# A change to a kernel

A Trainium2 kernel in raw Bass. Each change is traced through the code before it is run; then its result is given, and at the end why.

## The inputs

From the reference program:

~~~python
kernel_name = 'mk_xattn_ffn_d1_seqx_r8_8a40aa'
~~~

The reference program's inputs, by name, type and shape:

~~~text
x: float32 [4, 256, 128]
ctx_768: float32 [4, 256, 96]
L0_xattn_q_w: float32 [128, 128]
L0_xattn_q_b: float32 [128]
L0_xattn_kv_w: float32 [96, 256]
L0_xattn_kv_b: float32 [256]
L0_xattn_proj_w: float32 [128, 128]
L0_xattn_proj_b: float32 [128]
L0_ffn_ln1_w: float32 [128]
L0_ffn_ln2_w: float32 [128]
L0_ffn_Wq: float32 [128, 128]
L0_ffn_bq: float32 [128]
L0_ffn_Wk: float32 [128, 32]
L0_ffn_bk: float32 [32]
L0_ffn_Wv: float32 [128, 32]
L0_ffn_bv: float32 [32]
L0_ffn_qn_w: float32 [8]
L0_ffn_kn_w: float32 [8]
L0_ffn_Wg: float32 [8, 8]
L0_ffn_bg: float32 [8]
L0_ffn_Wo: float32 [128, 128]
L0_ffn_bo: float32 [128]
L0_ffn_Wr: float32 [128, 8]
L0_ffn_br: float32 [8]
L0_ffn_W1: float32 [8, 128, 512]
L0_ffn_b1: float32 [8, 512]
L0_ffn_W2: float32 [8, 256, 128]
L0_ffn_b2: float32 [8, 128]
~~~

## The kernel

This version passes the check below. Parts that the changes do not touch are left out, as marked.

~~~python
import numpy as np
import concourse.bass as bass
from concourse import mybir
from contextlib import ExitStack
B, T, C = 4, 256, 128
CD = 96
H, HD = 16, 8
G = 4
E, HID = 8, 256
P = 128
TT = T // P
NT = B * TT
QKV = C + 2 * G * HD
NPART = 3
ROWS = NPART * NPART * HD
KROWS = 96
RING = 3
PRING = 4
UNITS, BEATS = 4, 8
# ... lines 20 to 33 left out
def tuned(nc, x, ctxT, cols, rows, wq, wk, wv, wp, wqkv, wg, wo, wr, w1, w2, bias, ident, tri, rope,
# ... lines 35 to 39 left out
    with ctx:
# ... lines 41 to 59 left out
        IDB = sb("IDB", [P, P], bf16)
# ... lines 61 to 84 left out
        QA = [sb(f"QA{i}", [KROWS, H, T], bf16) for i in range(RING)]
        KA = [sb(f"KA{i}", [KROWS, H, T], bf16) for i in range(RING)]
        VA = [sb(f"VA{i}", [P, TT, H, 32]) for i in range(RING)]
        VB = [sb(f"VB{i}", [P, TT, G, 32]) for i in range(RING)]
        NEGM = sb("NEGM", [P, TT, H])
        MHL = sb("MHL", [P, 2, H, TT], bf16)
        MTS = sb("MTS", [2 * TT * H, P], bf16)
# ... lines 92 to 102 left out
        NH2 = H + G
# ... lines 104 to 145 left out
        MS = ps("MS", 512)
        MSB = MS[:, :].bitcast(bf16)
# ... lines 148 to 150 left out
        ld = {k: sem(f"ld_{k}") for k in ("x0", "x1", "ctx", "cols", "rows", "id", "wqk", "wv", "wp", "wqkv",
                                          "tri", "rope", "wg", "wo", "wr", "w1", "w2", "bias", "rev", "num", "pad")}
        cst = sem("constants_ready")
# ... lines 154 to 165 left out
        mx_taken = sem("mx_taken")
        mhl = sem("mhl")
        m_t = sem("m_t")
        mts = sem("mts")
        m_rows = [sem(f"m_rows{i}") for i in range(RING)]
# ... lines 171 to 183 left out
        stacked = [sem(f"stacked{i}") for i in range(RING)]
        o_sb = sem("o_sb")
        o_t = sem("o_t")
        on = sem("on")
        on_t = sem("on_t")
        ont = sem("ont")
        pj = sem("pj")
# ... lines 191 to 193 left out
        hz = sem("hz")
        hz_t = sem("hz_t")
# ... lines 196 to 201 left out
        qn_t = sem("qn_t")
# ... lines 203 to 209 left out
        h2 = sem("h2")
        h2_t = sem("h2_t")
# ... lines 212 to 220 left out
        ids = sem("ids")
        idx = sem("idx")
        gathered = [sem(f"gathered{j}") for j in range(ET)]
        tr_ps = sem("tr_ps")
        hj = sem("hj")
        u_ps = sem("u_ps")
        tj = sem("tj")
        aj = sem("aj")
        ta_ps = sem("ta_ps")
        at_sb = sem("at_sb")
        y_ps = sem("y_ps")
        done = sem("done")
        scattered = sem("scattered")
        block = ctx.enter_context(nc.Block())
        NE = 2 * B
# ... lines 236 to 253 stand in the diff
                    return g
            return None
        def expert_steps(k, i):
            now = BEATS * k + i
            if now < LAST:
                return [(g, now - START[g]) for g in range(GROUPS) if -1 <= now - START[g] < ET + 3]
            return [(g, s) for g in range(GROUPS) for s in range(-1, ET + 3) if START[g] + s >= LAST]
        def rows_of(n, lo, hi):
            if n < ET:
                return GR[:, n, lo:hi]
            j = n - ET
            return EX[j // 4][:, 2 * C * (j % 4) + lo:2 * C * (j % 4) + hi]
        def has_tile(j):
            return 0 <= j < ET
        def nbanks(e):
            return 16 if e < B else 12
# ... lines 270 to 277 left out
        def banks_before(e):
            return sum(nbanks(i) for i in range(e))
        def ring_uses(e, per=1):
            return (e // RING + 1) * per
        @block.sync
        def _(sp):
# ... lines 284 to 289 left out
            for i in range(RING):
                sp.dma_start(KA[i][ROWS:KROWS, :, :].rearrange("p h t -> p (h t)").bitcast(fp32),
                             ones_row.broadcast_to([KROWS - ROWS, H * T // 2])).then_inc(ld["pad"], 16)
                sp.dma_start(QA[i][ROWS:KROWS, :, :].rearrange("p h t -> p (h t)").bitcast(fp32),
                             zero_row.broadcast_to([KROWS - ROWS, H * T // 2])).then_inc(ld["pad"], 16)
            def stack(e):
                nk = H if e < B else G
# ... lines 297 to 302 left out
                if e >= RING:
                    sp.wait_ge(scores, BEATS * (e - RING + 1))
                sp.wait_ge(q_out, 16 * NPART * (e + 1))
                sp.dma_start(QA[e % RING][0:ROWS, :, :].rearrange("p h t -> p (h t)"),
                             q_rows[e].rearrange("i j (d h) t -> (i j d) (h t)", h=H)).then_inc(stacked[e % RING], 16)
                sp.wait_ge(k_out, 16 * NPART * (e + 1))
                sp.dma_start(KA[e % RING][0:ROWS, 0:nk, :].rearrange("p h t -> p (h t)"),
                             k_e.rearrange("i j (d h) t -> (i j d) (h t)", h=nk)).then_inc(stacked[e % RING], 16)
            for k in range(SLOTS):
                if has(k, B):
                    stack(k)
                if B <= k < NE:
                    stack(k)
            for b in range(B):
                sp.wait_ge(h2, b + 1)
# ... lines 318 to 324 left out
        def _(pool):
            n = [0]
            def link(ins):
                n[0] += 1
                ins.then_inc(pool_step, 1)
                pool.wait_ge(pool_step, n[0])
# ... lines 331 to 335 left out
            pool.tensor_scalar(QBS[:, :], COL[:, C_QB:C_QB + 1], SCALE, None, ALU.mult).then_inc(cst, 1)
            pool.tensor_scalar(QNS[:, :], COL[:, C_QN:C_QN + 1], SCALE, None, ALU.mult).then_inc(cst, 1)
            pool.tensor_scalar(BGH[:, :], COL[:, C_BG:C_BG + 1], 0.5, None, ALU.mult).then_inc(cst, 1)
# ... lines 339 to 344 left out
            def split_rest(e):
                pool.wait_ge(part1, e + 1)
                pool.tensor_tensor(R1[:, :, :], QKF[:, :, :], PT[:, 0, :, :], ALU.subtract).then_inc(rest1, 1)
                pool.wait_ge(rest1, e + 1)
                pool.wait_ge(part2, e + 1)
                pool.tensor_tensor(PT[:, 2, :, :], R1[:, :, :], PT[:, 1, :, :], ALU.subtract).then_inc(part3, 1)
            ln1_rstd(0)
            pool.wait_ge(ld["id"], 16)
            pool.tensor_copy(IDB[:, :], ID[:, :]).then_inc(cst, 1)
            nv = 0
            for i in range(RING):
                for V_, nh in ((VA[i], H), (VB[i], G)):
# ... lines 357 to 362 left out
            for j in range(4):
                pool.tensor_copy(TRIB[:, j, :], TRI[:, :]).then_inc(cst, 1)
# ... lines 365 to 371 left out
            def bias_parts():
# ... lines 373 to 376 left out
                link(pool.tensor_tensor(BF[:, :], BF[:, :], BPT[:, 0, :], ALU.subtract))
                link(pool.tensor_copy(BPT[:, 1, :], BF[:, :]))
                link(pool.tensor_tensor(BPT[:, 2, :], BF[:, :], BPT[:, 1, :], ALU.subtract))
                for c in range(NPART):
                    pool.dma_start(BROW[c:c + 1, :], BPT[:, c, :]).then_inc(bias_rows, 16)
            def ln2_rstd(b):
                pool.wait_ge(mv2, b + 1)
                if b:
                    pool.wait_ge(hz, b)
# ... lines 386 to 390 left out
                for t in range(TT):
                    link(pool.tensor_scalar(Z[:, t, :], X1[:, TT * b + t, :],
                                            MV2[:, t, 0:1], SM2[:, 2, t:t + 1], ALU.subtract, ALU.mult))
# ... lines 394 to 396 left out
            def head_squares(b):
# ... lines 398 to 402 left out
                if b >= RING:
                    pool.wait_ge(pv, BEATS * (B + b - RING + 1))
                for s in range(2):
                    pool.tensor_copy(
                        VB[b % RING][:, :, :, 8 * s:8 * s + 8].rearrange("p k (r s) c -> p k r s c", s=2)[:, :, :, s, :],
                        QKVS[:, :, NH2 * HD:QKV].rearrange("p k (r s c) -> p k r s c", s=2, c=HD)[:, :, :, s, :])\
                        .then_inc(vb, 1)
            def rms3(b):
                pool.wait_ge(ss3, b + 1)
                if b:
                    pool.wait_ge(h2, b)
                rsqrt(SS3[:, 1, :], SS3[:, 0, :], TT, 1.0 / C, 1e-6).then_inc(rstd3, 1)
            def causal(e, i):
                u, kt = i // 2, i % 2
                w = T if kt == 0 else P
                g = BEATS * e + i
                pool.wait_ge(probs, g + 1)
                v = EX[g % PRING][:, 0:4 * w].rearrange("p (j t) -> p j t", j=4)[:, :, 0:P]
                pool.affine_select(out=v, in_=v, pattern=[[0, 4], [1, P]], compare_op=ALU.is_ge, fill=0.0,
                                   base=0, channel_multiplier=-1).then_inc(masked, 1)
# ... lines 423 to 427 left out
            def gather(g, j):
                if j == 0:
                    pool.wait_ge(idx, g + 1)
                    if g:
                        pool.wait_ge(pv, BEATS * NE)
                    for b in range(B * g // GROUPS, B * (g + 1) // GROUPS):
                        pool.wait_ge(h_stored[b], 16)
                pool.indirect_dma_start(rows_of(ET * g + j, 0, 2 * C), None, h_rows[g],
                                        bass.IndirectOffsetOnAxis(IDX[g][:, 0, j:j + 1], 0))\
                    .then_inc(gathered[j], 16)
            def scatter(g, j):
                pool.wait_ge(done, ET * g + j + 1)
                pool.indirect_dma_start(out, bass.IndirectOffsetOnAxis(IDX[g][:, 1, j:j + 1], 0),
                                        rows_of(ET * g + j, C, 2 * C), None, bounds_check=B * T - 1, oob_is_err=False)\
                    .then_inc(scattered, 16)
            for k in range(SLOTS):
# ... lines 444 to 451 stand in the diff
                    if i == 1 and has(k, B) and k:
                        split_rest(k)
                    b = at("qn_t", k, i)
                    if b is not None:
                        split_rest(b + 4)
                    b = at("pj", k, i)
                    if b is not None:
                        ln2_rstd(b)
                    b = at("wo", k, i)
                    if b is not None:
                        pool.wait_ge(xp, b + 1)
                        pool.tensor_tensor(HR[:, TT * b:TT * b + TT, 1, :], X1[:, TT * b:TT * b + TT, :],
                                           XP[:, :, :], ALU.add).then_inc(rr, 1)
                        rms3(b)
                    if k == 2 and i == 4:
                        bias_parts()
                    for g in range(GROUPS):
                        n0 = BEATS * k + i - ROUTE[g] - GATHER_LAG
# ... lines 470 to 481 left out
        def _(act):
            n = [0]
            def link(ins):
                n[0] += 1
                ins.then_inc(act_step, 1)
                act.wait_ge(act_step, n[0])
# ... lines 488 to 495 left out
            act.dma_start(WO[:, :], wo).then_inc(ld["wo"], 16)
# ... lines 497 to 502 left out
            def split(e):
# ... lines 504 to 507 left out
                act.activation(PT[:, 0, :, :], QKF[:, :, :], ACT.Copy).then_inc(part1, 1)
                act.wait_ge(rest1, e + 1)
                act.activation(PT[:, 1, :, :], R1[:, :, :], ACT.Copy).then_inc(part2, 1)
            def expert_step(g, s):
                if has_tile(s + 1):
                    n = ET * g + s + 1
                    act.wait_ge(tr_ps, n + 1)
                    if n >= 2:
                        act.wait_ge(u_ps, n - 1)
                    act.activation(HJ[n % 2][:, :], TRJ, ACT.Copy, scale=COL[:, C_LN2:C_LN2 + 1])\
                        .then_inc(hj, 1)
                if has_tile(s):
                    n = ET * g + s
                    act.wait_ge(u_ps, n + 1)
                    if n >= 2:
                        act.wait_ge(aj, n - 1)
                    act.activation(TJ[n % 2][:, :], U[n % 2][:, HID:2 * HID], ACT.Tanh, scale=0.5).then_inc(tj, 1)
            def qkf_free(e):
                if e:
                    act.wait_ge(rest1, e)
# ... lines 528 to 537 stand in the diff
                        act.activation(EX[g % PRING][:, 0:w], S[g % 2][:, 0:w], ACT.Exp).then_inc(probs, 1)
                    if i == 0 and has(k, B):
                        act.wait_ge(xn_t, k + 1)
                        if k:
                            act.wait_ge(qk_ps, k)
                        act.activation(XNT[:, :], MS[:, 0:T], ACT.Copy).then_inc(xnt, 1)
                    if i == 1 and has(k, B):
                        act.wait_ge(qk_ps, k + 1)
                        act.wait_ge(cst, 1)
                        act.wait_ge(ld["cols"], 16)
                        qkf_free(k)
                        act.activation(QKF[:, 0, :], MS[:, 0:T], ACT.Identity, bias=QBS[:, :], scale=SCALE)
                        act.activation(QKF[:, 1, :], MS[:, T:2 * T], ACT.Identity,
                                       bias=COL[:, C_KB:C_KB + 1]).then_inc(qkf, 1)
                        split(k)
                    b = at("hz_t", k, i)
                    if b is not None:
                        act.wait_ge(hz_t, b + 1)
                        if b:
                            act.wait_ge(qkv_ps, b)
                        act.activation(HT[:, :], MS[:, 0:T], ACT.Copy, scale=COL[:, C_LN1:C_LN1 + 1]).then_inc(ht, 1)
                    b = at("qn_t", k, i)
                    if b is not None:
                        act.wait_ge(qn_t, b + 1)
                        qkf_free(b + 4)
                        act.activation(QKF[:, 0, :], MS[:, 0:T], ACT.Copy, scale=QNS[:, :])
                        act.activation(QKF[0:G * HD, 1, :], MS[0:G * HD, T:2 * T], ACT.Copy,
                                       scale=COL[0:G * HD, C_KN:C_KN + 1]).then_inc(qkf, 1)
                        split(b + 4)
                    b = at("wo", k, i)
                    if b is not None:
# ... lines 569 to 575 left out
                    b = at("h2_t", k, i)
                    if b is not None:
                        act.wait_ge(h2_t, b + 1)
                        if b:
                            act.wait_ge(lg_ps, b)
                        act.activation(H2T[:, :], MS[:, 0:T], ACT.Copy,
                                       scale=COL[:, C_LN2:C_LN2 + 1]).then_inc(h2t, 1)
                    b = at("o_sb", k, i)
                    if b is not None:
                        act.wait_ge(pv, BEATS * (b + 1))
                        if b:
                            act.wait_ge(o_t, b)
                        act.activation(OS[:, :], O[:, :], ACT.Copy).then_inc(o_sb, 1)
                    b = at("on_t", k, i)
                    if b is not None:
                        act.wait_ge(on_t, b + 1)
                        if 3 < k <= 7:
                            act.wait_ge(pj, b)
                        elif k > 7:
                            act.wait_ge(gated, b - 4)
                            act.wait_ge(gate_ps, b - 4)
                        act.activation(ONT[:, :], MS[:, 0:T], ACT.Copy).then_inc(ont, 1)
                    b = at("gate", k, i)
                    if b is not None:
                        act.wait_ge(gate_ps, b + 1)
                        if b:
# ... lines 602 to 617 stand in the diff
                expert_step(g, s)
        @block.vector
        def _(dve):
            n = [0]
            def link(ins):
                n[0] += 1
                ins.then_inc(dve_step, 1)
                dve.wait_ge(dve_step, n[0])
            def statistics(src, st, mv):
                for t in range(TT):
                    last = dve.bn_stats(st[:, t, :], src[:, t, :])
                link(last)
                for t in range(TT):
                    last = dve.bn_aggr(mv[:, t, :], st[:, t, :])
                return last
            def maxima(e, k):
                heads, q, w = bank_of(e, k)
                g = banks_before(e) + k
                if k == 0 and e:
                    dve.wait_ge(mhl, e)
                dve.wait_ge(mx_scores, g + 1)
# ... lines 639 to 644 stand in the diff
                dve.wait_ge(ld["rows"], 16)
                if b >= RING:
                    dve.wait_ge(pv, BEATS * (b - RING + 1))
                for s in range(2):
                    for t in range(TT):
                        last = dve.tensor_tensor(
                            VA[b % RING][:, t, :, 8 * s:8 * s + 8]
                            .rearrange("p (r s j) c -> p r s j c", s=2, j=4)[:, :, s, :, :],
                            MS[:, C * t:C * t + C].rearrange("p (r s j c) -> p r s j c", s=2, j=4, c=HD)[:, :, s, :, :],
                            ROW[:, R_VB:R_VB + C].rearrange("p (r s j c) -> p r s j c", s=2, j=4, c=HD)[:, :, s, :, :],
                            ALU.add)
                last.then_inc(va, 1)
            def total(out_, in_):
                return dve.tensor_reduce(out=out_, in_=in_, axis=AX.X, op=ALU.add)
            def route(g):
                oh_ = OH[:, GT_ * g:GT_ * g + GT_, :]
# ... lines 661 to 686 left out
                dve.tensor_tensor(SLOT[:, 2, :], SLOT[:, 0, :], SLOT[:, 1, :], ALU.subtract)
# ... lines 688 to 713 left out
                    n = ET * g + s - 1
                    dve.wait_ge(ta_ps, n + 1)
                    if n >= 2:
                        dve.wait_ge(y_ps, n - 1)
                    dve.tensor_copy(AT[n % 2][:, :], TA).then_inc(at_sb, 1)
                if has_tile(s - 2):
                    n = ET * g + s - 2
                    dve.wait_ge(y_ps, n + 1)
                    dve.scalar_tensor_tensor(rows_of(n, C, 2 * C), Y, 0.5, rows_of(n, C, 2 * C),
                                             ALU.mult, ALU.add).then_inc(done, 1)
            for k in range(SLOTS):
                for i in range(BEATS):
                    if i == 0 and has(k, B):
                        b = k
                        dve.wait_ge(ld["x1" if b else "x0"], 16)
# ... lines 729 to 737 stand in the diff
                        if b:
                            dve.wait_ge(xn_t, b)
                        for t in range(TT):
                            last = dve.tensor_scalar(XN[:, t, :], X[:, TT * b + t, :], MV1[:, t, 0:1],
                                                     SM1[:, 0, t:t + 1], ALU.subtract, ALU.mult)
                        last.then_inc(xn, 1)
                    if i == 3 and has(k, B):
                        values(k)
                    b = at("qkv", k, i)
                    if b is not None:
                        dve.wait_ge(qkv_ps, b + 1)
                        if b:
                            dve.wait_ge(sq, b)
                            dve.wait_ge(vb, 2 * b)
                        dve.tensor_tensor(QKVS[:, :, :], MS[:, 0:TT * QKV].rearrange("p (t c) -> p t c", t=TT),
                                          ROW[:, None, R_BQKV:R_BQKV + QKV].broadcast_to([P, TT, QKV]), ALU.add)                            .then_inc(qkvs, 1)
                        dve.wait_ge(qkvs, b + 1)
                        dve.wait_ge(ld["rope"], 16)
                        qk = QKVS[:, :, 0:NH2 * HD].rearrange("p t (c h) -> p t c h", c=HD)
                        hh = HD // 2
                        dve.tensor_tensor(ROT[:, :, :, :], qk,
                                          ROPE[:, :, 0, :, None].broadcast_to([P, TT, HD, NH2]), ALU.mult)
                        dve.tensor_tensor(ROTS[:, :, 0:hh, :], qk[:, :, hh:HD, :],
                                          ROPE[:, :, 1, 0:hh, None].broadcast_to([P, TT, hh, NH2]), ALU.mult)
# ... lines 762 to 767 stand in the diff
                        dve.wait_ge(ssq, b + 1)
                        link(dve.tensor_scalar(SSQ[:, :], SSQ[:, :], 1.0 / HD, 1e-6, ALU.mult, ALU.add))
                        link(dve.tensor_scalar(RQ[:, :].bitcast(i32), SSQ[:, :].bitcast(i32), 1, None,
                                               ALU.logical_shift_right))
                        link(dve.tensor_scalar(RQ[:, :].bitcast(i32), RQ[:, :].bitcast(i32), -1.0, float(0x5F3759DF),
                                               ALU.mult, ALU.add))
                        for _ in range(NEWTON):
                            link(dve.scalar_tensor_tensor(RT[:, :], RQ[:, :], -0.5, RQ[:, :], ALU.mult, ALU.mult))
                            link(dve.tensor_tensor(RT[:, :], RT[:, :], SSQ[:, :], ALU.mult))
                            link(dve.scalar_tensor_tensor(RQ[:, :], RT[:, :], 1.5, RQ[:, :], ALU.add, ALU.mult))
                        if b:
                            dve.wait_ge(qn_t, b)
                        rq_ = RQ[:, :].rearrange("p (t h) -> p t h", t=TT)
                        dve.tensor_tensor(QN[:, :, 0:C].rearrange("p t (c h) -> p t c h", c=HD), ROT[:, :, :, 0:H],
                                          rq_[:, :, None, 0:H].broadcast_to([P, TT, HD, H]), ALU.mult)
                        dve.tensor_tensor(QN[:, :, C:C + G * HD].rearrange("p t (c h) -> p t c h", c=HD),
                                          ROT[:, :, :, H:NH2],
                                          rq_[:, :, None, H:NH2].broadcast_to([P, TT, HD, G]), ALU.mult).then_inc(qn, 1)
                    b = at("wo", k, i)
                    if b is not None:
                        dve.wait_ge(wo_ps, b + 1)
                        dve.wait_ge(z_ready, b + 1)
                        if b:
                            dve.wait_ge(h2, b)
# ... lines 792 to 795 left out
                    b = at("h2", k, i)
                    if b is not None:
# ... lines 798 to 800 left out
                        last.then_inc(h2, 1)
                    b = at("router", k, i)
                    if b is not None:
# ... lines 804 to 815 left out
                    b = at("o_t", k, i)
                    if b is not None:
                        dve.wait_ge(o_t, b + 1)
                        if b:
                            dve.wait_ge(on_t, b)
                        v = MS[:, :].rearrange("p (a c) -> p a c", c=32)
                        link(dve.reciprocal(RC[:, :, :], v[:, :, 16:18]))
                        dve.tensor_tensor(ON[:, :, :].rearrange("p a (s c) -> p a s c", s=2),
                                          v[:, :, 0:16].rearrange("p a (s c) -> p a s c", s=2),
                                          RC[:, :, :, None].broadcast_to([P, 16, 2, HD]), ALU.mult).then_inc(on, 1)
                    b = at("pj", k, i)
                    if b is not None:
                        dve.wait_ge(pj, b + 1)
                        dve.wait_ge(xb_ready, 1)
                        if b:
                            dve.wait_ge(z_ready, b)
                        dve.tensor_tensor(X1[:, TT * b:TT * b + TT, :],
                                          MS[:, 0:T].rearrange("p (t c) -> p t c", t=TT),
                                          XB[:, TT * b:TT * b + TT, :], ALU.add).then_inc(x1, 1)
                        dve.wait_ge(x1, b + 1)
                        link(statistics(X1[:, TT * b:TT * b + TT, :], ST2, MV2))
                        var = MV2[:, :, 1]
# ... lines 838 to 843 stand in the diff
                        for t in range(TT):
                            last = dve.tensor_scalar(HZ[:, t, :], X1[:, TT * b + t, :], MV2[:, t, 0:1],
                                                     SM2[:, 3, t:t + 1], ALU.subtract, ALU.mult)
                        last.then_inc(hz, 1)
                    b = at("gate", k, i)
                    if b is not None:
                        dve.wait_ge(th, b + 1)
# ... lines 851 to 863 stand in the diff
                    g = routing(k, i, 2)
                    if g is not None:
                        indices(g)
                    for g, s in expert_steps(k, i):
                        expert_step(g, s)
            for g, s in expert_steps(SLOTS, 0):
                expert_step(g, s)
        @block.tensor
        def _(pe):
            last_reader = [None]
            def take_misc(reader, count):
                if last_reader[0]:
                    pe.wait_ge(*last_reader[0])
                last_reader[0] = (reader, count)
            def mm(out_, lhsT, rhs, start=True, stop=True, **kw):
                return nc.tensor.matmul(out_, lhsT, rhs, start=start, stop=stop, **kw)
# ... lines 880 to 883 left out
            def score_beat(e, i):
                u, kt = i // 2, i % 2
                g = BEATS * e + i
                if i == 0:
                    pe.wait_ge(m_rows[e % RING], 32 * ring_uses(e))
                    if e == B:
                        pe.wait_ge(ld["tri"], 16)
                if g >= 2:
                    pe.wait_ge(probs, g - 1)
                qa, ka = QA[e % RING], KA[e % RING]
                for j in range(4):
                    if e < B:
                        last = mm(S[g % 2][:, T * j:T * j + T], ka[:, 4 * u + j, P * kt:P * kt + P], qa[:, 4 * u + j, :])
                    elif kt == 0:
                        if j % 2 == 0:
                            last = mm(S[g % 2][:, T * j:T * j + 2 * T], ka[:, u, 0:P],
                                      qa[:, 4 * u + j:4 * u + j + 2, :])
                    elif j == 0:
                        last = mm(S[g % 2][:, 0:4 * P], ka[:, u, P:T], qa[:, 4 * u:4 * u + 4, P:T])
                last.then_inc(scores, 1)
            def max_bank(e, k):
                heads, q, w = bank_of(e, k)
                g = banks_before(e) + k
                if k == 0:
                    pe.wait_ge(stacked[e % RING], 32 * ring_uses(e))
                    if e == 0:
                        pe.wait_ge(ld["pad"], 32 * RING)
                if g >= 2:
                    pe.wait_ge(mx_taken, g - 1)
                qa, ka, m = QA[e % RING], KA[e % RING], MX[g % 2]
                causal = e >= B
                for n_, h in enumerate(heads):
                    last = mm(m[:, w * n_:w * n_ + w], qa[:, h, P * q:P * q + P], ka[:, h if e < B else h // 4, 0:w],
                              stop=not causal, skip_group_check=causal, start=not causal or n_ == 0)
                if causal:
                    if e == B and k == 0:
                        pe.wait_ge(cst, 8)
                    nh = len(heads)
                    last = mm(m[:, 0:nh * w].rearrange("p (h t) -> p h t", t=w)[:, :, w - P:w], IDB[:, :],
                              TRIB[:, 0:nh, :], start=False, skip_group_check=True)
                last.then_inc(mx_scores, 1)
            def pv_beat(e, i):
                u, kt = i // 2, i % 2
                g = BEATS * e + i
                r, s = u // 2, u % 2
                if i == 0:
                    if e < B:
                        pe.wait_ge(va, e + 1)
                    else:
                        pe.wait_ge(vb, 2 * (e - B + 1))
                    if e:
                        pe.wait_ge(o_sb, e)
                if e < B:
                    pe.wait_ge(probs, g + 1)
                else:
                    pe.wait_ge(masked, g - BEATS * B + 1)
                w, q0 = (T, 0) if e < B or kt == 0 else (P, P)
                for j in range(4):
                    V_ = VA[e % RING][:, kt, 4 * u + j, :] if e < B else VB[(e - B) % RING][:, kt, u, :]
                    last = mm(O[32 * j:32 * j + 32, T * r + q0:T * r + q0 + w], V_,
                              EX[g % PRING][:, w * j:w * j + w], start=s == 0 and kt == 0, stop=s == 1 and kt == 1,
                              tile_position=(0, 32 * j), skip_group_check=True)
                last.then_inc(pv, 1)
            def rank_tokens(g):
                if g == 0:
                    pe.wait_ge(route_cst, 2)
                    pe.wait_ge(mx_taken, banks_before(NE))
# ... lines 951 to 979 left out
            def expert_step(g, s):
                if s == -1:
                    load_expert(g, 0)
                    load_expert(g, 1)
                    if g == 0:
# ... lines 985 to 987 left out
                        pe.wait_ge(probs, BEATS * NE)
# ... lines 989 to 1008 left out
                        pe.wait_ge(at_sb, n)
                    for c in range(2):
                        last = nc.tensor.transpose(TA[:, P * c:P * c + P], AJ[n % 2][:, P * c:P * c + P],
                                                   ID[:, :])
                    last.then_inc(ta_ps, 1)
                if has_tile(s - 2):
                    n = ET * g + s - 2
                    pe.wait_ge(at_sb, n + 1)
                    if n:
                        pe.wait_ge(done, n)
                    else:
                        pe.wait_ge(o_sb, NE)
                    mm(Y, ONEB[0:KROWS, :], BROW[:, bass.ds(expert[n] * BIAS + 2 * HID, C)], stop=False)
                    for c in range(2):
                        last = mm(Y, AT[n % 2][:, P * c:P * c + P],
                                  W2F[:, bass.ds(expert[n] * (2 * C) + C * c, C)], start=False, stop=c == 1)
# ... lines 1025 to 1040 stand in the diff
                        take_misc(xnt, k + 1)
                        pe.wait_ge(xn, k + 1)
                        transposes(xn_t, XN)
                    if i == 1 and has(k, B):
                        if k == 0:
                            pe.wait_ge(ld["wqk"], 32)
                            pe.wait_ge(ld["ctx"], 16)
                        take_misc(qkf, k + 1)
                        mm(MS[:, 0:T], WQ[:, :], XNT[:, :])
                        mm(MS[:, T:2 * T], WK[:, :], CT[:, T * k:T * k + T]).then_inc(qk_ps, 1)
                    if i == 3 and has(k, B):
                        if k == 0:
                            pe.wait_ge(ld["wv"], 16)
                        take_misc(va, k + 1)
                        for t in range(TT):
                            last = mm(MS[:, C * t:C * t + C], CT[:, T * k + P * t:T * k + P * t + P], WV[:, :])
                        last.then_inc(v_ps, 1)
                    b = at("hz_t", k, i)
                    if b is not None:
                        take_misc(ht, b + 1)
                        pe.wait_ge(hz, b + 1)
                        transposes(hz_t, HZ)
                    b = at("qkv", k, i)
                    if b is not None:
                        if k == 4:
                            pe.wait_ge(ld["wqkv"], 16)
                        take_misc(qkvs, b + 1)
# ... lines 1068 to 1070 left out
                    b = at("qn_t", k, i)
                    if b is not None:
                        take_misc(qkf, k + 1)
# ... lines 1074 to 1078 left out
                        last.then_inc(qn_t, 1)
                    b = at("wo", k, i)
                    if b is not None:
                        take_misc(xp, b + 1)
                        pe.wait_ge(gated, b + 1)
                        if b == 0:
                            pe.wait_ge(ld["wo"], 16)
# ... lines 1086 to 1088 left out
                    b = at("h2_t", k, i)
                    if b is not None:
                        take_misc(h2t, b + 1)
                        pe.wait_ge(h2, b + 1)
                        transposes(h2_t, HR[:, TT * b:TT * b + TT, 0, :])
                    b = at("router", k, i)
                    if b is not None:
                        if b == 0:
                            pe.wait_ge(ld["wr"], 16)
                        take_misc(oh, b + 1)
# ... lines 1099 to 1102 left out
                    b = at("o_t", k, i)
                    if b is not None:
                        take_misc(on, b + 1)
                        pe.wait_ge(o_sb, b + 1)
# ... lines 1107 to 1110 left out
                        last.then_inc(o_t, 1)
                    b = at("on_t", k, i)
                    if b is not None:
                        take_misc(ont, b + 1)
                        pe.wait_ge(on, b + 1)
                        for t in range(TT):
                            last = nc.tensor.transpose(MS[:, P * t:P * t + P],
                                                       ON[:, 8 * t:8 * t + 8, :].rearrange("p a c -> p (a c)"), ID[:, :])
                        last.then_inc(on_t, 1)
                    b = at("pj", k, i)
                    if b is not None:
                        if k == 3:
                            pe.wait_ge(ld["wp"], 16)
                        take_misc(x1, b + 1)
                        pe.wait_ge(ont, b + 1)
                        for t in range(TT):
                            last = mm(MS[:, C * t:C * t + C], ONT[:, P * t:P * t + P], WP[:, :])
                        last.then_inc(pj, 1)
                    b = at("gate", k, i)
                    if b is not None:
                        if k == 7:
                            pe.wait_ge(ld["wg"], 16)
# ... lines 1133 to 1145 stand in the diff
                    g = routing(k, i, 1)
                    if g is not None:
                        name_slots(g)
                    for g, s in expert_steps(k, i):
                        expert_step(g, s)
            for g, s in expert_steps(SLOTS, 0):
                expert_step(g, s)
_INS = ("x", "ctxT", "cols", "rows", "wq", "wk", "wv", "wp", "wqkv", "wg", "wo", "wr", "w1", "w2", "bias",
        "ident", "tri", "rope", "revs", "numbers", "ones_row", "zero_row")
def rope_table():
    inv = (1.0 / 10000.0 ** (np.arange(0, HD, 2, dtype=np.float32) / HD)).astype(np.float32)
    f = np.arange(T, dtype=np.float32)[:, None] * inv[None, :]
    c, s = np.cos(f).astype(np.float32), np.sin(f).astype(np.float32)
    return np.stack([np.concatenate([c, c], 1), np.concatenate([-s, s], 1)], 1)
def layout(x, ctx_768, L0_xattn_q_w, L0_xattn_q_b, L0_xattn_kv_w, L0_xattn_kv_b, L0_xattn_proj_w,
           L0_xattn_proj_b, L0_ffn_ln1_w, L0_ffn_ln2_w, L0_ffn_Wq, L0_ffn_bq, L0_ffn_Wk, L0_ffn_bk,
# ... lines 1162 to 1178 left out
    cols[:, C_QN] = np.repeat(L0_ffn_qn_w, H)
    cols[:G * HD, C_KN] = np.repeat(L0_ffn_kn_w, G)
    cols[:, C_BG] = np.tile(L0_ffn_bg, H)
# ... lines 1182 to 1185 left out
    for h in range(H):
        wg[HD * h:HD * h + HD, HD * h:HD * h + HD] = L0_ffn_Wg
    ii = np.arange(P)
    d = {
# ... lines 1190 to 1195 left out
        "wg": wg, "wo": by_quadrant(L0_ffn_Wo), "wr": L0_ffn_Wr,
# ... lines 1197 to 1204 left out
        "ones_row": np.full((1, H * T // 2), 0x3F803F80, np.uint32).view(f),
        "zero_row": np.zeros((1, H * T // 2), f),
    }
    return {k: np.ascontiguousarray(v) for k, v in d.items()}
def program(nc, shapes):
    aps = [nc.dram_tensor(f"in_{k}", s, d, kind="ExternalInput").ap() for k, s, d in shapes]
    bf16 = mybir.dt.bfloat16
    q_rows = nc.dram_tensor("q_rows", [2 * B, NPART, NPART, H * HD, T], bf16, kind="Internal").ap()
    k_rows = nc.dram_tensor("k_rows", [B, NPART, NPART, H * HD, T], bf16, kind="Internal").ap()
# ... lines 1214 to 1226 left out
~~~

## The check

Each version is built for the chip and then run in the instruction-level simulator with its race detector on. The run must end, and the outputs must be finite and agree with the reference within bounds. A version can fail by a data race, a semaphore race, a deadlock, NaN or inf, wrong values, a read of memory that it has not written, or a refusal by the build. The simulator fills memory that was never written with NaN and refuses most reads of bytes that still belong to an earlier tile.

## Change 1, to the kernel above

~~~diff
--- before.py
+++ after.py
@@ -236,18 +236,27 @@
         SLOTS = NE + 4
         def has(i, n=NE):
             return 0 <= i < n
-        AT1 = {"pj": 4, "hz_t": 6, "qkv": 7, "qn_t": 10}
-        AT2 = {"gate": 4, "wo": 6, "h2": 7, "h2_t": 8, "router": 9}
-        BOTH = {"o_sb": 1, "o_t": 2, "on_t": 3}
+        AT1 = {"pj": 6, "hz": 7, "hz_t": 8, "qkv": 9, "norms": 10, "qn_t": 11}
+        AT2 = {"gate": 6, "wo": 8, "h2": 9, "h2_t": 10, "router": 11}
+        BOTH = {"o_sb": 3, "o_t": 4, "on_t": 5}
         def at(step, k, i):
             for table, first, n in ((AT1, 0, B), (AT2, B, B), (BOTH, 0, NE)):
                 if step in table:
                     b, beat = divmod(BEATS * (k - 3 - first) + i - table[step], BEATS)
                     return b if beat == 0 and has(b, n) else None
-        ROUTE = (9 * BEATS + 3, 11 * BEATS + 2)
-        START = (10 * BEATS, 11 * BEATS + 5)
+        ROUTE = (9 * BEATS + 4, 11 * BEATS + 4)
+        START = (10 * BEATS + 3, 11 * BEATS + 8)
         GATHER_LAG = 3
         LAST = SLOTS * BEATS
+        LAG = 2
+        def attention_at(k, i, behind=0):
+            g = BEATS * (k - 2) + i - LAG - behind
+            return divmod(g, BEATS) if 0 <= g < BEATS * NE else None
+        def banks_at(k, i):
+            if not has(k - 1):
+                return ()
+            n = nbanks(k - 1)
+            return range(n * i // BEATS, n * (i + 1) // BEATS)
         def routing(k, i, lag=0):
             for g in range(GROUPS):
                 if BEATS * k + i == ROUTE[g] + lag:
@@ -444,8 +453,9 @@
                 for i in range(BEATS):
                     if i == 0 and has(k, B) and k:
                         ln1_rstd(k)
-                    if B <= k - 2 < NE:
-                        causal(k - 2, i)
+                    now = attention_at(k, i)
+                    if now and now[0] >= B:
+                        causal(*now)
                     b = at("qkv", k, i)
                     if b is not None:
                         head_squares(b)
@@ -528,10 +538,10 @@
                     act.wait_ge(part1, e)
             for k in range(SLOTS):
                 for i in range(BEATS):
-                    if has(k - 2):
-                        e = k - 2
-                        g = BEATS * e + i
-                        w = 4 * T if e < B or i % 2 == 0 else 4 * P
+                    if attention_at(k, i):
+                        e, beat = attention_at(k, i)
+                        g = BEATS * e + beat
+                        w = 4 * T if e < B or beat % 2 == 0 else 4 * P
                         act.wait_ge(scores, g + 1)
                         if g >= PRING:
                             act.wait_ge(pv, g - PRING + 1)
@@ -602,16 +612,17 @@
                             act.wait_ge(gated, b)
                             act.wait_ge(ss3, b)
                         act.activation(TH[:, :], MS[:, 0:T], ACT.Tanh, bias=BGH[:, :], scale=0.5).then_inc(th, 1)
-                    if i == 6 and has(k - 1):
-                        act.wait_ge(m_t, k)
-                        if k > 1:
-                            act.wait_ge(m_rows[(k - 2) % RING], 32 * ring_uses(k - 2))
+                    if i == 0 and has(k - 2):
+                        e = k - 2
+                        act.wait_ge(m_t, e + 1)
+                        if e:
+                            act.wait_ge(m_rows[(e - 1) % RING], 32 * ring_uses(e - 1))
                         act.activation(MTS[:, :], MSB[0:2 * TT * H, 0:P], ACT.Copy).then_inc(mts, 1)
-                        act.wait_ge(mts, k)
+                        act.wait_ge(mts, e + 1)
                         for part in range(2):
                             r = ROWS + part
-                            act.dma_start(QA[(k - 1) % RING][r:r + 1, :, :].rearrange("p h (q t) -> p (h q) t", q=TT),
-                                          MTS[part * TT * H:(part + 1) * TT * H, :]).then_inc(m_rows[(k - 1) % RING], 16)
+                            act.dma_start(QA[e % RING][r:r + 1, :, :].rearrange("p h (q t) -> p (h q) t", q=TT),
+                                          MTS[part * TT * H:(part + 1) * TT * H, :]).then_inc(m_rows[e % RING], 16)
                     for g, s in expert_steps(k, i):
                         expert_step(g, s)
             for g, s in expert_steps(SLOTS, 0):
@@ -639,6 +650,13 @@
                 dve.tensor_reduce(out=NEGM[:, q, heads[0]:heads[-1] + 1],
                                   in_=MX[g % 2][:, 0:len(heads) * w].rearrange("p (h t) -> p h t", t=w),
                                   axis=AX.X, op=ALU.max, negate=True).then_inc(mx_taken, 1)
+            def minus_maxima(e):
+                dve.wait_ge(mx_taken, banks_before(e + 1))
+                if e:
+                    dve.wait_ge(m_t, e)
+                link(dve.tensor_copy(MHL[:, 0, :, :], NEGM[:, :, :].rearrange("p q h -> p h q")))
+                dve.tensor_tensor(MHL[:, 1, :, :], NEGM[:, :, :].rearrange("p q h -> p h q"), MHL[:, 0, :, :],
+                                  ALU.subtract).then_inc(mhl, 1)
             def values(b):
                 dve.wait_ge(v_ps, b + 1)
                 dve.wait_ge(va_zero, 4 * (b % RING) + 2)
@@ -729,9 +747,10 @@
                         if b:
                             dve.wait_ge(rstd1, b)
                         statistics(X[:, TT * b:TT * b + TT, :], ST, MV1).then_inc(mv1, 1)
-                    if has(k - 1):
-                        for kk in range(3 * i, min(3 * i + 3, nbanks(k - 1))):
-                            maxima(k - 1, kk)
+                    if i == 0 and has(k - 2):
+                        minus_maxima(k - 2)
+                    for kk in banks_at(k, i):
+                        maxima(k - 1, kk)
                     if i == 0 and has(k, B):
                         b = k
                         dve.wait_ge(rstd1, b + 1)
@@ -762,6 +781,8 @@
                         link(dve.tensor_tensor(ROTS[:, :, hh:HD, :], qk[:, :, 0:hh, :],
                                                ROPE[:, :, 1, hh:HD, None].broadcast_to([P, TT, hh, NH2]), ALU.mult))
                         link(dve.tensor_tensor(ROT[:, :, :, :], ROT[:, :, :, :], ROTS[:, :, :, :], ALU.add))
+                    b = at("norms", k, i)
+                    if b is not None:
                         dve.wait_ge(sq, b + 1)
                         dve.tensor_reduce(out=SSQ[:, :], in_=SQ[:, :, :].rearrange("p t (c h) -> p t h c", c=HD),
                                           axis=AX.X, op=ALU.add).then_inc(ssq, 1)
@@ -838,6 +859,8 @@
                         link(dve.tensor_scalar(SM2[:, 1, :], var, 1e-5, 1e-6, ALU.add, ALU.mult))
                         dve.tensor_scalar(SM2[:, 0, :], var, 1e-5, None, ALU.add)
                         dve.tensor_tensor(SM2[:, 1, :], SM2[:, 1, :], var, ALU.add).then_inc(mv2, 1)
+                    b = at("hz", k, i)
+                    if b is not None:
                         dve.wait_ge(rstd2, b + 1)
                         if b:
                             dve.wait_ge(hz_t, b)
@@ -851,13 +874,6 @@
                         if b:
                             dve.wait_ge(wo_ps, b)
                         dve.scalar_tensor_tensor(GT[:, :], TH[:, :], 1.0, ONT[:, :], ALU.add, ALU.mult)                            .then_inc(gated, 1)
-                    if i == 6 and has(k - 1):
-                        dve.wait_ge(mx_taken, banks_before(k))
-                        if k > 1:
-                            dve.wait_ge(m_t, k - 1)
-                        link(dve.tensor_copy(MHL[:, 0, :, :], NEGM[:, :, :].rearrange("p q h -> p h q")))
-                        dve.tensor_tensor(MHL[:, 1, :, :], NEGM[:, :, :].rearrange("p q h -> p h q"), MHL[:, 0, :, :],
-                                          ALU.subtract)                            .then_inc(mhl, 1)
                     g = routing(k, i)
                     if g is not None:
                         route(g)
@@ -1025,16 +1041,22 @@
                     last.then_inc(y_ps, 1)
             for k in range(SLOTS):
                 for i in range(BEATS):
-                    g = BEATS * (k - 2) + i - 2
-                    steps = ([lambda: score_beat(k - 2, i)] if has(k - 2) else []) \
-                        + ([lambda: pv_beat(g // BEATS, g % BEATS)] if 0 <= g < BEATS * NE else [])
-                    if has(k - 1):
-                        for kk in range(3 * i, min(3 * i + 3, nbanks(k - 1))):
-                            max_bank(k - 1, kk)
-                            if steps:
-                                steps.pop(0)()
-                    for step in steps:
-                        step()
+                    banks = list(banks_at(k, i))
+                    for kk in banks[:1]:
+                        max_bank(k - 1, kk)
+                    if attention_at(k, i):
+                        score_beat(*attention_at(k, i))
+                    for kk in banks[1:]:
+                        max_bank(k - 1, kk)
+                    if i == 0 and has(k - 2):
+                        take_misc(mts, k - 1)
+                        pe.wait_ge(mhl, k - 1)
+                        if k == 2:
+                            pe.wait_ge(cst, 4)
+                        nc.tensor.transpose(MSB[0:2 * TT * H, 0:P], MHL[:, :, :, :].rearrange("p a h t -> p (a h t)"),
+                                            IDB[:, :]).then_inc(m_t, 1)
+                    if attention_at(k, i, 2):
+                        pv_beat(*attention_at(k, i, 2))
                     if i == 0 and has(k, B):
                         if k == 0:
                             pe.wait_ge(ld["id"], 16)
@@ -1133,13 +1155,6 @@
                         take_misc(th, b + 1)
                         pe.wait_ge(ont, b + 5)
                         mm(MS[:, 0:T], WG[:, :], ONT[:, :]).then_inc(gate_ps, 1)
-                    if i == 6 and has(k - 1):
-                        take_misc(mts, k)
-                        pe.wait_ge(mhl, k)
-                        if k == 1:
-                            pe.wait_ge(cst, 4)
-                        nc.tensor.transpose(MSB[0:2 * TT * H, 0:P], MHL[:, :, :, :].rearrange("p a h t -> p (a h t)"),
-                                            IDB[:, :]).then_inc(m_t, 1)
                     g = routing(k, i)
                     if g is not None:
                         rank_tokens(g)
~~~

### Trace

1. The hunks in order, without judgement.
 - Schedule: new beats in `AT1`, `AT2`, `BOTH`; new keys `hz` and `norms`; `ROUTE` becomes (76, 92) and `START` (83, 96) in global beats. `attention_at` (LAG 2) and `banks_at` are new.
 - Pool: `causal` follows `attention_at`.
 - ACT, exponentials: `S`, `EX`, `probs` follow `attention_at`.
 - ACT, maxima rows: the `MTS` copy and its two DMAs into `QA` move from beat 6 of slot e+1 to beat 0 of slot e+2 (`m_t`, `mts`, `m_rows`).
 - DVE: a new function `minus_maxima` (`NEGM`, `MHL`, `mhl`), called at beat 0 of slot e+2; the beat-6 block is removed. `maxima` follows `banks_at`.
 - DVE: `norms` (`SQ`, `SSQ`, `RQ`, `QN`) and `hz` (`HZ`) get beats of their own.
 - PE: max banks, score, pv are reordered; the `MHL` transpose into `MSB` (PSUM `MS`) moves to beat 0, and the beat-6 block is removed.

2. Does `banks_at` cover every bank once? For n=16 the bounds 16*i//8 give two per beat. For n=12 the bounds are 0,1,3,4,6,7,9,10,12, so one or two per beat and twelve in all. PE and DVE use the same ranges, and k-1 runs 0 to 7. `max_bank` still waits `mx_taken >= g-1` before it reuses `MX[g % 2]`. Coverage is complete.

3. Can `NEGM` be overwritten before `minus_maxima` has read it? At slot k, beat 0, DVE runs `minus_maxima(k-2)` and then `maxima(k-1, 0)`. The latter has `if k == 0 and e: dve.wait_ge(mhl, e)`; with e = k-1 that is `mhl >= k-1`, the count that `minus_maxima(k-2)` produces. `MHL` itself is guarded by `dve.wait_ge(m_t, e)`, and the read of `MHL[:, 0]` follows a `link`. These orders hold through semaphores.

4. Attention. The first `attention_at` is at global beat 18 (k=2, i=2) with g=0; g=63 falls at beat 81. pv lags by two and ends at beat 83. At k=2, i=2, `score_beat(0,0)` waits `m_rows[0] >= 32`, filled by two ACT DMAs of 16 issued at k=2, i=0. So the new beat-0 maxima work must finish before attention starts.

5. `MS` on the PE at beat 0 deserves a walk, since two users of it now share the beat. The helper is:
 `if last_reader[0]: pe.wait_ge(*last_reader[0])`, then `last_reader[0] = (reader, count)`.
 Each taker therefore waits for the reader named by the previous taker.
 At k=2, i=0 the PE runs, in order:
 - `max_bank(1,0)`; there is no score, since `attention_at(2,0)` has g=-2; then `max_bank(1,1)`.
 - `if i == 0 and has(k - 2): take_misc(mts, k - 1)`, which sets `last_reader` to (`mts`, 1); `pe.wait_ge(mhl, 1)`; `cst >= 4`; the transpose that increments `m_t` to 1.
 - no pv.
 - `if i == 0 and has(k, B)`: `take_misc(xnt, k + 1)`, which now issues `pe.wait_ge(mts, 1)`.
 - `pe.wait_ge(xn, 3)` and `transposes(xn_t, XN)`, the third call for `xn_t`.
 So the third XN transpose cannot be issued until `mts` is 1.

6. Who increments `mts`? Only ACT: `act.activation(MTS[:, :], MSB[0:2 * TT * H, 0:P], ACT.Copy).then_inc(mts, 1)`. Where does it stand in ACT's stream at k=2, i=0? The order in the beat is:
 - exponentials: none, as `attention_at(2,0)` is None;
 - `if i == 0 and has(k, B)`: `act.wait_ge(xn_t, k + 1)`, that is `xn_t >= 3`, then `XNT`;
 - the `at(...)` blocks;
 - only then `if i == 0 and has(k - 2)`, with `act.wait_ge(m_t, 1)` and the `MTS` copy.
 ACT therefore stands at `xn_t >= 3` before the instruction that would raise `mts`.

7. Can something else raise `xn_t` to 3? The printed code passes it only to `transposes(xn_t, XN)`, called once per k < 4. The body of `transposes` is left out; its consumers count one per call (`xn_t, k + 1`, `hz_t, b + 1`, `h2_t, b + 1`). After k=0 and k=1 it is 2. Nor can ACT run ahead: the Trainium skill's PSUM page gives ScalarE a strict FIFO queue, and a `wait_ge` blocks what follows it. The page on TensorE allows only LDWEIGHTS to be pulled ahead while matmuls keep program order, so the transpose does not overtake the PE's wait either.

8. The cycle at k=2 is thus: the PE waits for `mts >= 1` before the XN transposes; ACT waits for `xn_t >= 3` before the `MTS` copy. Each needs the other's later instruction. Could an earlier stall hide it? At k=0 and k=1 `has(k - 2)` is false, so no `mts` reader enters `take_misc`. For slot 2 DVE computes `minus_maxima(0)` from banks of slot 1; even if it stopped, the run would still not end. The old code had the block at beat 6, where ACT met no XNT wait between the transpose and its copy, so the order was consistent.

9. Remaining places, briefly. `qkv` for b=0 is now k=4, i=1, matching `if k == 4: pe.wait_ge(ld["wqkv"], 16)`. `gate` for b=0 is k=7, i=6, matching the `wg` wait, and `pj` for b=0 is k=3, i=6, matching `wp`. `qn_t` is k=4+b, i=3, so `take_misc(qkf, k + 1)` still equals b+5.

10. `hz` at beat 7 comes between `mv2` (beat 6) and `hz_t` (beat 8), and keeps `rstd2` and the `hz_t` guard. `norms` at beat 10 comes between `qkv` (9) and `qn_t` (11), and keeps its `sq` wait.

11. Routing: the router for b=1 is at beat 75, before `ROUTE[0]`=76; for b=3 at 91, before 92. `START[1]`=96 equals `LAST`, so s=-1 runs in the loop at 95 and the rest in the tail. The distance between groups stays 13. The code that schedules the remaining gathers is left out, and nothing rests on it here.

12. Weighing: the lock in steps 5 to 8 depends on program order alone, so it occurs on every schedule, in slot 2, before any attention beat and before any output is written. No data race or wrong value was found to come earlier in the printed lines. The forecast is a hang: PE and ACT wait on each other for ever at slot 2, beat 0.

Verdict before the run: it deadlocks (chance of passing: 3 in 100).

### Result

The version deadlocked.

~~~text
DeadlockException: Deadlock detected!
simulate(): machine quiescent with 12 timeline(s) still parked — deadlock:
  Core 0: ACT waits for PE, PE waits for ACT.
  Core 0: ACT is stuck at I-645 (EventSemaphore, just before kernel.py:553): xn_t (Sem145) is 2 and must be >= 3. PE I-2245 (Matmult, kernel.py:898) would add 1, but comes 2 instructions after I-2243, where PE is stuck; 1 more instruction would add to it.
  Core 0: PE is stuck at I-2243 (EventSemaphore, just before kernel.py:898): mts (Sem137) is 0 and must be >= 1. ACT I-648 (Activation, kernel.py:620) would add 1, but comes 2 instructions after I-645, where ACT is stuck; 7 more instructions would add to it.
  Core 0: SP is stuck at I-87 (DMACopy, kernel.py:309): part3 (Sem155) is 2 and must be >= 3. PL I-243 (TensorTensor, kernel.py:359) would add 1, but comes 2 instructions after I-240, where PL is stuck; 5 more instructions would add to it.
~~~

## Trying a fix

Steps 5 to 8 found this fault. ACT is stuck at I-645 with `xn_t` 2 where 3 is needed, and PE at I-2243 with `mts` 0 where 1 is needed. SP's wait on `part3` is only a consequence. A repair must put ACT's `MTS` copy before `XNT`, and equally before `HT` at `hz_t`.

~~~diff
--- before.py
+++ after.py
@@ -547,4 +547,15 @@
                             act.wait_ge(pv, g - PRING + 1)
                         act.activation(EX[g % PRING][:, 0:w], S[g % 2][:, 0:w], ACT.Exp).then_inc(probs, 1)
+                    if i == 0 and has(k - 2):
+                        e = k - 2
+                        act.wait_ge(m_t, e + 1)
+                        if e:
+                            act.wait_ge(m_rows[(e - 1) % RING], 32 * ring_uses(e - 1))
+                        act.activation(MTS[:, :], MSB[0:2 * TT * H, 0:P], ACT.Copy).then_inc(mts, 1)
+                        act.wait_ge(mts, e + 1)
+                        for part in range(2):
+                            r = ROWS + part
+                            act.dma_start(QA[e % RING][r:r + 1, :, :].rearrange("p h (q t) -> p (h q) t", q=TT),
+                                          MTS[part * TT * H:(part + 1) * TT * H, :]).then_inc(m_rows[e % RING], 16)
                     if i == 0 and has(k, B):
                         act.wait_ge(xn_t, k + 1)
@@ -613,15 +624,4 @@
                             act.wait_ge(ss3, b)
                         act.activation(TH[:, :], MS[:, 0:T], ACT.Tanh, bias=BGH[:, :], scale=0.5).then_inc(th, 1)
-                    if i == 0 and has(k - 2):
-                        e = k - 2
-                        act.wait_ge(m_t, e + 1)
-                        if e:
-                            act.wait_ge(m_rows[(e - 1) % RING], 32 * ring_uses(e - 1))
-                        act.activation(MTS[:, :], MSB[0:2 * TT * H, 0:P], ACT.Copy).then_inc(mts, 1)
-                        act.wait_ge(mts, e + 1)
-                        for part in range(2):
-                            r = ROWS + part
-                            act.dma_start(QA[e % RING][r:r + 1, :, :].rearrange("p h (q t) -> p (h q) t", q=TT),
-                                          MTS[part * TT * H:(part + 1) * TT * H, :]).then_inc(m_rows[e % RING], 16)
                     for g, s in expert_steps(k, i):
                         expert_step(g, s)
~~~

ACT now reads `MS` at beat 0 in the order in which PE fills it: `MTS`, then `XNT` or `HT`. The transpose needs only `mhl`, the previous `MS` reader and constants, none of which comes later on ACT. The exponentials stay in front, and PE issues their scores before the transpose. All counts are unchanged. The remaining risk is a second fault in the new schedule, such as an expert alias in left-out lines; the printed waits examined agree. Chance of passing: 85 in 100.

The patched version passed the check.

The run confirms that the cycle is gone and that the simulator finds no other fault; the patched version was not run on a chip. The patch cures the fault by giving ACT the order of PE. No part of the change is given up. The "must" in the try is too strong: moving the transpose on PE behind its `XN`, `hz_t` and `wo` blocks, with ACT's order left as in change 1, would also remove the cycle; that is untested.

## Why change 1 failed

The rule comes from the code: where two in-order streams hand one buffer over several times in a beat, both must take the hand-overs in one order. In the passing kernel the maxima block stood at beat 6 on both engines, apart from the XN work and behind `hz_t` and `wo` on each. A chip would hang too, since ScalarE is strict FIFO and matmuls keep program order.

The trace in hindsight. The forecast of a hang was right, by the real cause. Steps 5 to 8 decided it, and they hold; the patched version, which changes only ACT's order, passed.

Step 11's distance of 13 holds for `START`, which was 80 and 93 and is now 83 and 96; the distance in `ROUTE` went from 15 (75 and 90) to 16 (76 and 92), which the step does not mention.

Step 7 rested on the omitted body of `transposes`; the message's value for `xn_t` settles it.

To carry over. When a block that uses a shared buffer moves next to another user of it, compare the order of the two blocks in the producer's stream and the reader's stream, for each pair of users that meets.
